# A change to a kernel

A Trainium2 kernel in raw Bass. Each change is traced through the code before it is run; then its result is given, and at the end why.

## The inputs

From the reference program:

~~~python
kernel_name = 'mk_adaln_d2_jaxref_r8_4f40ed'
~~~

The reference program's inputs, by name, type and shape:

~~~text
L0_attn_x: float32 [16, 512, 128]
L0_attn_w_attn: float32 [128, 384]
L0_attn_w_proj: float32 [128, 128]
L0_ffn_W_r: float32 [128, 128]
L0_ffn_W_k: float32 [128, 128]
L0_ffn_W_v: float32 [128, 128]
L0_ffn_mu_r: float32 [128]
L0_ffn_mu_k: float32 [128]
L0_c: float32 [16, 128]
L0_wmod: float32 [128, 768]
L1_attn_Wq: float32 [128, 128]
L1_attn_Wk: float32 [128, 128]
L1_attn_Wv: float32 [128, 128]
L1_attn_Wg: float32 [128, 128]
L1_attn_Wo: float32 [128, 128]
L1_attn_gn_w: float32 [128]
L1_attn_gn_b: float32 [128]
L1_ffn_Wqkv: float32 [384, 128]
L1_ffn_bqkv: float32 [384]
L1_ffn_Wo: float32 [128, 128]
L1_ffn_bo: float32 [128]
L1_ffn_g1: float32 [128]
L1_ffn_be1: float32 [128]
L1_ffn_g2: float32 [128]
L1_ffn_be2: float32 [128]
L1_ffn_Wg: float32 [8, 128]
L1_ffn_W1: float32 [8, 128, 512]
L1_ffn_b1: float32 [8, 512]
L1_ffn_W2: float32 [8, 512, 128]
L1_ffn_b2: float32 [8, 128]
L1_c: float32 [16, 128]
L1_wmod: float32 [128, 768]
~~~

## The kernel

This version passes the check below. Parts that the changes do not touch are left out, as marked.

~~~python
from contextlib import ExitStack
import concourse.bass as bass
from concourse import mybir
F32 = mybir.dt.float32
I32 = mybir.dt.int32
U32 = mybir.dt.uint32
ALU = mybir.AluOpType
ACT = mybir.ActivationFunctionType
AX = mybir.AxisListType
B, T, C = 16, 512, 128
P = 128
TPB = T // P
NT = B * TPB
H, D = 16, 8
# ... lines 15 to 18 left out
E, DF = 8, 512
FC = DF // P
SLOTS = 71
CAP = B * T + P
# ... lines 23 to 30 left out
def wait(e, sem, value):
    if isinstance(value, int) and value <= 0:
        return
    e.wait_ge(sem, value)
def prologue(nc, A, K):
    with ExitStack() as ctx:
# ... lines 37 to 64 left out
        def diagonals(e, g, done):
            if g >= 2:
                e.wait_ge(wg_ps, g - 1)
            e.tensor_tensor(diag[:, g % 2, :, :], K.ident[:, :].unsqueeze(1).to_broadcast([P, 4, P]),
                            gates[:, g // 4, 4 * (g % 4):4 * (g % 4) + 4].unsqueeze(2).to_broadcast([P, 4, P]),
                            ALU.mult).then_inc(done, 1)
        with nc.Block() as block:
            @block.sync
            def _(sp):
                sp.dma_start(craw[0:16, :], A["L0_c"]).then_inc(s_c, 16)
                sp.dma_start(craw[16:32, :], A["L1_c"]).then_inc(s_c, 16)
                sp.dma_start(K.ident[:, :], A["k_ident"]).then_inc(ident_in, 16)
# ... lines 77 to 85 left out
            def _(act):
# ... lines 87 to 96 left out
                act.dma_start(K.blk[:, :, :], A["k_blk"].rearrange("p (h j) -> p h j", h=H)).then_inc(s_tab, 16)
# ... lines 98 to 102 left out
                for g in range(3):
                    n = min(4, 11 - 4 * g)
                    act.wait_ge(wt_ps, g + 1)
                    act.activation(K.W[:, 4 * g:4 * g + n, :].rearrange("p a b -> p (a b)"), ps[2 + g][:, 0:n * P],
                                   ACT.Copy).then_inc(wt_done, 1)
                act.wait_ge(wt_ps, 4)
                act.activation(K.wg8[:, :], ps[5][:, 0:E], ACT.Copy).then_inc(wt_done, 1)
                for g in range(12):
                    act.wait_ge(wg_ps, g + 1)
                    act.activation(K.wgate[:, g // 4, 4 * (g % 4):4 * (g % 4) + 4, :].rearrange("p a b -> p (a b)"),
                                   ps[6 + g % 2][:, :], ACT.Copy).then_inc(wg_done, 1)
            @block.tensor
            def _(pe):
                pe.wait_ge(s_c, 32)
                pe.wait_ge(ident_in, 16)
                pe.transpose(ps[0][:, 0:32], craw[:, :], K.ident[0:32, 0:32]).then_inc(csT, 1)
# ... lines 119 to 129 left out
                for i in range(11):
# ... lines 131 to 133 left out
                    else:
                        mm = pe.transpose(o, raw[:, i, :], K.ident[:, :])
                    if i % 4 == 3 or i == 10:
                        mm.then_inc(wt_ps, 1)
                pe.transpose(ps[5][:, 0:E], raw8[:, :], K.ident[0:E, 0:E]).then_inc(wt_ps, 1)
# ... lines 139 to 162 left out
            def _(v):
# ... lines 164 to 199 left out
                for n in range(48, NT):
# ... lines 201 to 203 left out
def finish_stats_vector(v, K, var_ready, std_ready, rstd_ready, part=0, n=slice(0, NT)):
# ... lines 205 to 219 left out
def finish_stats_scalar(act, K, var_ready, std_ready, rstd_ready, part=0, n=slice(0, NT)):
# ... lines 221 to 223 left out
def tile_stats(v, K, x, n, done):
    v.bn_stats(K.bn[:, ds(n, 1), :].rearrange("p a f -> p (a f)"), x[:, ds(n, 1), :].rearrange("p a f -> p (a f)"))\
     .then_inc(done, 1)
def attention(nc, A, K, layer):
    J = 9 if layer == 0 else 8
    SC = D * J
    NP = NT // 2
    heads = [(0, 6), (6, 11), (11, 16)]
    sh, scl = (SA0, CA0) if layer == 0 else (SA1, CA1)
    K.cleared = sorted(nc.released_uncleared_semaphores)
    with ExitStack() as ctx:
        sb = lambda n, s, d=F32: ctx.enter_context(nc.sbuf_tensor(f"a{layer}_{n}", s, d))
        sem = lambda n: ctx.enter_context(nc.semaphore(f"a{layer}_{n}"))
        pb = lambda n: ctx.enter_context(nc.psum_tensor(f"a{layer}_{n}", [P, 512], F32))
        pS = [pb(f"pS{c}") for c in range(3)]
        pR, pT, pQ, pI, pO = pb("pR"), pb("pT"), pb("pQ"), pb("pI"), pb("pO")
        xn = sb("xn", [P, TPB, P])
        hT = sb("hT", [P, TPB * P])
        qk = sb("qk", [P, 2, TPB, P])
        vv = sb("vv", [P, TPB, H, J])
        kv = sb("kv", [P, TPB, H, J, D])
        tt = sb("tt", [P, TPB, H, J, D + 1])
        R = sb("R", [P, H, J])
        qT = sb("qT", [P, P])
        nd = sb("nd", [P, 2, H, J])
        rec = pO[:, 256:256 + 2 * H]
        y = sb("y", [P, 2, P])
        yT = sb("yT", [P, 2, P])
        if layer == 0:
            ea = sb("ea", [P, 2, 2 * P])
            eb = sb("eb", [P, 2, 2 * P])
            den = pO[:, 256 + 2 * H:256 + 4 * H]
            wqkv = K.wqkv0[:, :]
        else:
            ra = sb("ra", [P, 2, 2 * P])
            rb = sb("rb", [P, 2, 2 * P])
            gate = [K.wgate[:, 0, 4 * s:4 * s + 4, :].rearrange("p a f -> p (a f)") for s in range(3)]
            sq = sb("sq", [P, 2, P])
            vs = sb("vs", [P, 2 * H])
            sd = sb("sd", [P, 2 * H])
            yaff = sb("yaff", [P, 2 * P])
            wqkv = K.W[:, W_Q1:W_V1 + 1, :].rearrange("p a b -> p (a b)")
        var_ready, std_ready, rstd_ready = sem("var"), sem("std"), sem("rstd")
        half_done, tab_in = sem("half_done"), sem("tab_in")
        xn_ready, xn_T, hT_ready = sem("xn_ready"), sem("xn_T"), sem("hT_ready")
        qkv_ps, v_ready, e_ready, qk_ready = sem("qkv_ps"), sem("v_ready"), sem("e_ready"), sem("qk_ready")
        ones_set, relu_done = sem("ones_set"), sem("relu_done")
        gate_ps, gate_ready, rope_read, rope_b = sem("gate_ps"), sem("gate_ready"), sem("rope_read"), sem("rope_b")
        kv_ready, u_done, t_done, red_done = sem("kv_ready"), sem("u_done"), sem("t_done"), sem("red_done")
        p_done, r_ready, q_T, qT_ready = sem("p_done"), sem("r_ready"), sem("q_T"), sem("qT_ready")
        inter_ps, inter_ready = sem("inter_ps"), sem("inter_ready")
        den_done, rec_done, y_ready, y_T, yT_ready = (sem("den_done"), sem("rec_done"), sem("y_ready"),
                                                      sem("y_T"), sem("yT_ready"))
# ... lines 277 to 284 stand in the diff
            return t[:, ds(n, 1), :].rearrange("p a f -> p (a f)")
        def column(t, n):
            return t[:, ds(n, 1)]
        def pair(b, u, d):
            if isinstance(b, int) and not 0 <= 2 * b + u + d < NP:
                return None
            return b + (u + d) // 2, (u + d) % 2
        def known(b, d):
            return not isinstance(b, int) or b + d < B
        def qk_count(b, t):
            return 4 * b + t + 1 if layer == 0 else 2 * b + t // 2 + 1
        def act_normalise(act, b, t):
            wait(act, xn_T, 4 * b - 3 + t)
            act.activation(xn[:, t, :], tile(K.X, 4 * b + t), ACT.Identity, bias=column(K.nmr, 4 * b + t),
                           scale=column(K.rstd, 4 * b + t)).then_inc(xn_ready, 1)
        def pe_transpose_x(pe, b):
            for t in range(TPB):
                pe.wait_ge(xn_ready, 4 * b + t + 1)
                if t == 0:
                    wait(pe, hT_ready if layer == 0 else gate_ready, b)
                pe.transpose(pT[:, t * P:(t + 1) * P], xn[:, t, :], K.ident[:, :]).then_inc(xn_T, 1)
        def act_modulate(act, b):
            act.wait_ge(xn_T, 4 * b + 4)
            wait(act, qkv_ps, 4 * b)
            if layer == 1:
                wait(act, gate_ps, b)
            act.activation(hT[:, :], pT[:, :], ACT.Identity, bias=column(K.mod[:, sh, :], b),
                           scale=column(K.mod[:, scl, :], b)).then_inc(hT_ready, 1)
        def bank_of(b, t, start):
            return (pQ, pO, pI, pR)[t] if start else pQ
        def pe_qkv(pe, b, t, start=False):
            m = 4 * b + t
            pe.wait_ge(hT_ready, b + 1)
# ... lines 318 to 324 stand in the diff
            pQ = bank_of(b, t, start)
            act.wait_ge(qkv_ps, m + 1)
            wait(act, kv_ready, 2 * b - 2 + t // 2 + 1)
            if t < 3:
                wait(act, p_done, 3 * b - 3 + t + 1)
            act.activation(vv[:, t, :, 0:D], pQ[:, 2 * P:3 * P].rearrange("p (h j) -> p h j", h=H),
                           ACT.Copy).then_inc(v_ready, 1)
            if layer == 0:
                wait(act, e_ready, m - 1)
                act.activation(ea[:, t % 2, :], pQ[:, 0:2 * P], ACT.Relu, scale=-1.0).then_inc(relu_done, 1)
                act.wait_ge(relu_done, m + 1)
                wait(act, qk_ready, m - 1)
                act.activation(eb[:, t % 2, :], ea[:, t % 2, :], ACT.Exp, scale=-1.0).then_inc(e_ready, 1)
        def slot_free(e, b, t):
            wait(e, kv_ready, 2 * b - 2 + t // 2 + 1)
            wait(e, t_done, 3 * (4 * b + t - 3))
            wait(e, p_done, 3 * b - 3 + min(t + 1, 3))
            if t > 0:
                wait(e, q_T, 3 * b - 3 + t)
        def vec_qk(v, b, t, start=False):
            m = 4 * b + t
            pQ = bank_of(b, t, start)
            if layer == 0:
                v.wait_ge(e_ready, m + 1)
                v.wait_ge(v_ready, m + 1)
                slot_free(v, b, t)
                two = lambda a: a.rearrange("p (a f) -> p a f", a=2)
                v.scalar_tensor_tensor(out=qk[:, :, t, :], in0=two(pQ[:, 0:2 * P]), scalar=1.0,
                                       in1=two(eb[:, t % 2, :]), op0=ALU.add, op1=ALU.max).then_inc(qk_ready, 1)
            else:
                v.wait_ge(v_ready, m + 1)
                wait(v, qk_ready, 2 * b + t // 2)
                v.tensor_tensor(ra[:, t % 2, :], pQ[:, 0:2 * P], K.rope_c[:, t, :], ALU.mult).then_inc(rope_b, 1)
                pv = pQ[:, 0:2 * P].rearrange("p (g u i) -> p g u i", u=2, i=D // 2)
                rv = rb[:, t % 2, :].rearrange("p (g u i) -> p g u i", u=2, i=D // 2)
                sv = K.rope_s[:, t, :].rearrange("p (g u i) -> p g u i", u=2, i=D // 2)
                v.tensor_tensor(rv[:, :, 0, :], pv[:, :, 1, :], sv[:, :, 0, :], ALU.mult).then_inc(rope_b, 1)
                v.tensor_tensor(rv[:, :, 1, :], pv[:, :, 0, :], sv[:, :, 1, :], ALU.mult).then_inc(rope_read, 1)
        def pool_rope(pool, b, u):
# ... lines 364 to 366 left out
            slot_free(pool, b, t + 1)
            four = lambda r: r[:, :, :].rearrange("p t (a f) -> p a t f", a=2)
            pool.tensor_tensor(qk[:, :, t:t + 2, :], four(ra), four(rb), ALU.add).then_inc(qk_ready, 1)
        def pool_kv(pool, b, u):
            n, t = 2 * b + u, 2 * u
            pool.wait_ge(qk_ready, qk_count(b, t + 1))
            pool.wait_ge(v_ready, 4 * b + t + 2)
            wait(pool, u_done, 6 * (n - 1))
            kk = qk[:, 1, t:t + 2, :].rearrange("p t (h i) -> p (t h) i", h=H)
            rows = vv[:, t:t + 2, :, :].rearrange("p t h j -> p (t h) j")
            pool.tensor_tensor(kv[:, t:t + 2, :, :, :].rearrange("p t h j i -> p (t h) j i"),
                               kk.unsqueeze(2).to_broadcast([P, 2 * H, J, D]),
                               rows.unsqueeze(3).to_broadcast([P, 2 * H, J, D]), ALU.mult).then_inc(kv_ready, 1)
        def pe_states(pe, b, t):
            n = 4 * b + t
            pe.wait_ge(kv_ready, 2 * b + t // 2 + 1)
            flat = kv[:, t, :, :, :].rearrange("p h j i -> p (h j i)")
            for c, (h0, h1) in enumerate(heads):
# ... lines 385 to 394 stand in the diff
            wait(pe, r_ready, 3 * b + t)
            pe.wait_ge(v_ready, 4 * b + t + 1)
# ... lines 397 to 421 stand in the diff
                mm = pe.matmul(pO[:, k * P:(k + 1) * P], yT[:, k, :], tile(K.wgate[:, 0 if layer == 0 else 2, :, :], b),
                               start=True, stop=True)
            mm.then_inc(proj_ps, 1)
        def act_inter(act, b, t):
            n = 4 * b + t
            act.wait_ge(inter_ps, 3 * b + t)
            wait(act, red_done, n - 3)
            act.activation(tt[:, t, :, :, D], pI[:, 0:H * J].rearrange("p (h j) -> p h j", h=H),
# ... lines 430 to 446 stand in the diff
        def pool_gate(pool, b, u, slot):
            n = 2 * b + u
            pool.wait_ge(aff_done, n + 1)
            pool.wait_ge(gate_ready, b + 1)
            wait(pool, proj_ps, n)
            pool.tensor_tensor(yT[:, :, :].rearrange("p a f -> p (a f)"), yaff[:, :],
                               gate[slot][:, 2 * u * P:2 * (u + 1) * P], ALU.mult).then_inc(yT_ready, 1)
        def vec_product(v, b, t, c):
            n = 4 * b + t
            h0, h1 = heads[c]
            q = qk[:, 0, t, :].rearrange("p (h i) -> p h i", h=H)
            wait(v, red_done, n - 3)
            v.wait_ge(u_done, 3 * n + c + 1)
            v.tensor_tensor(tt[:, t, h0:h1, :, 0:D],
                            pS[c][:, 0:(h1 - h0) * SC].rearrange("p (h j i) -> p h j i", i=D, j=J),
                            q[:, h0:h1, :].unsqueeze(2).to_broadcast([P, h1 - h0, J, D]),
                            ALU.mult).then_inc(t_done, 1)
        def vec_state(v, b, t):
            v.wait_ge(p_done, 3 * b + t + 1)
            wait(v, inter_ps, 3 * b + t)
            v.tensor_tensor(R[:, :, :], pR[:, 0:H * J].rearrange("p (h j) -> p h j", h=H), K.blk[:, :, 0:J],
# ... lines 468 to 473 left out
        def vec_sum(v, b, t):
# ... lines 475 to 478 left out
            if t > 0:
                v.wait_ge(inter_ready, 3 * b + t)
                rows = D + 1
            wait(v, y_ready, 2 * b + t // 2)
# ... lines 483 to 496 left out
            act.wait_ge(var_done, n + 1)
            wait(act, rec_done, n)
            act.activation(sd[:, :], vs[:, :], ACT.Sqrt, bias=K.eps[:, 0:1], scale=1.0 / D).then_inc(sd_done, 1)
        def vec_var(v, b, u):
            n = 2 * b + u
            v.wait_ge(sq_done, n + 1)
            wait(v, sd_done, n)
            v.tensor_reduce(vs[:, :], sq[:, :, :].rearrange("p t (h j) -> p (t h) j", h=H), AX.X, ALU.add)\
             .then_inc(var_done, 1)
        def vec_rec(v, b, u):
            n = 2 * b + u
            wait(v, y_ready, n)
            if layer == 0:
                v.wait_ge(den_done, n + 1)
                v.reciprocal(rec, den).then_inc(rec_done, 1)
            else:
                v.wait_ge(sd_done, n + 1)
                v.reciprocal(rec, sd[:, :]).then_inc(rec_done, 1)
# ... lines 515 to 521 stand in the diff
        def vec_residual(v, b, u):
            n = 2 * b + u
            v.wait_ge(proj_ps, n + 1)
            wait(v, x_done, n)
            x = K.X[:, ds(4 * b + 2 * u, 2), :].rearrange("p a f -> p (a f)")
            v.tensor_tensor(x, pO[:, 0:2 * P], x, ALU.add).then_inc(x_done, 1)
        def vec_stats(v, b, u, k):
            v.wait_ge(x_done, 2 * b + u + 1)
            tile_stats(v, K, K.X, 4 * b + 2 * u + k, bn_done)
        def act_gate(act, b, slot):
            act.wait_ge(gate_ps, b + 1)
            wait(act, yT_ready, 2 * b - 4)
            act.activation(gate[slot], pT[:, :], ACT.Silu).then_inc(gate_ready, 1)
            act.preload_act_table_set("sqrt_and_others")
        def pe_gate(pe, b):
            pe.wait_ge(hT_ready, b + 1)
            pe.matmul(pT[:, :], K.W[:, W_G1, :], hT[:, :], start=True, stop=True).then_inc(gate_ps, 1)
# ... lines 539 to 569 stand in the diff
            if cur:
                if u == 0 and known(b, 1):
# ... lines 572 to 599 stand in the diff
            late = last and known(last[0], 1) and (last[0] + 1, 2 * last[1] + 1)
            if cur:
                vec_product(v, b, ta, 0)
            if layer == 0 and done:
                vec_stats(v, *done, 0)
            if layer == 1 and late:
                vec_qk(v, *late)
            if cur:
# ... lines 608 to 638 stand in the diff
                    vec_state(v, b, tb)
            if last:
                if layer == 1:
# ... lines 642 to 656 stand in the diff
                pe_transpose_x(pe, 0)
                for t in range(TPB):
                    pe_qkv(pe, 0, t, start=True)
                if layer == 1:
                    pe_gate(pe, 0)
                pe_states(pe, 0, 0)
                pe_transpose_x(pe, 1)
                pe.wait_ge(v_ready, 4)
                pe.wait_ge(qk_free, 4)
                for b in range(2):
                    for u in range(2):
                        pe_step(pe, b, u, first=(b == 0 and u == 0))
                with pe.Fori(2, B - 2) as b:
                    pe_step(pe, b, 0)
                    pe_step(pe, b, 1)
                for b in range(B - 2, B + 2):
                    for u in range(2):
                        pe_step(pe, b, u)
            @block.scalar
            def _(act):
                finish_stats_scalar(act, K, var_ready, std_ready, rstd_ready)
                act.wait_ge(ones_set, 1)
                for t in range(TPB):
                    act_normalise(act, 0, t)
                act_modulate(act, 0)
                for t in range(TPB):
                    act_qkv(act, 0, t, start=True)
                for t in range(TPB):
                    act_normalise(act, 1, t)
                if layer == 1:
                    act_gate(act, 0, 0)
# ... lines 688 to 690 left out
                if layer == 0:
                    with act.Fori(2, B - 2) as b:
                        act_step(act, b, 0, 0)
                        act_step(act, b, 1, 0)
                else:
                    with act.Fori(0, (B - 4) // 3) as i:
# ... lines 697 to 699 left out
                for b in range(B - 2, B + 1):
                    for u in range(2):
                        act_step(act, b, u, b, more=False)
                if layer == 1:
                    finish_stats_scalar(act, K, var_ready, std_ready, rstd_ready, 1, slice(0, 8))
            @block.vector
            def _(v):
                v.memset(vv[:, :, :, :], 1.0).then_inc(ones_set, 1)
                finish_stats_vector(v, K, var_ready, std_ready, rstd_ready)
                for t in range(TPB):
                    vec_qk(v, 0, t, start=True)
# ... lines 711 to 713 left out
                with v.Fori(2, B - 1) as b:
                    vec_step(v, b, 0)
                    vec_step(v, b, 1)
                for b in range(B - 1, B + 2):
# ... lines 718 to 720 left out
                if layer == 1:
# ... lines 722 to 724 left out
                    v.wait_ge(bn_done, 8)
                    finish_stats_vector(v, K, var_ready, std_ready, rstd_ready, 1, slice(0, 8))
            @block.gpsimd
            def _(pool):
                if layer == 1:
                    clear_semaphores(pool, K.cleared)
                    pool.tensor_tensor(K.gw[:, :], K.rows[:, 2, :], K.tab[:, 2, :], ALU.mult).then_inc(gw_ready, 1)
                    pool_rope(pool, 0, 0)
                pool_kv(pool, 0, 0)
                for b in range(2):
                    for u in range(2):
                        pool_step(pool, b, u, b)
                if layer == 0:
                    with pool.Fori(2, B - 2) as b:
                        pool_step(pool, b, 0, 0)
                        pool_step(pool, b, 1, 0)
                else:
                    with pool.Fori(0, (B - 4) // 3) as i:
# ... lines 743 to 749 stand in the diff
            def _(sp):
                if layer == 0:
                    row = lambda v: v.rearrange("(a n) -> a n", a=1)
                    sp.dma_start(K.rope_c[:, :, :], A["k_rope_c"].rearrange("(t p) n -> p t n", p=P)).then_inc(tab_in, 16)
                    sp.dma_start(K.rope_s[:, :, :], A["k_rope_s"].rearrange("(t p) n -> p t n", p=P)).then_inc(tab_in, 16)
                    sp.dma_start(K.mask[:, :], A["k_mask"]).then_inc(tab_in, 16)
                    for i, v in enumerate(("g1", "be1", "g2", "be2")):
                        sp.dma_start(K.rows[:, i, :], row(A["L1_ffn_" + v]).to_broadcast([P, P])).then_inc(tab_in, 16)
                    sp.dma_start(K.w1[:, :, 0:DF], A["L1_ffn_W1"].rearrange("e d f -> d e f")).then_inc(tab_in, 16)
                    sp.dma_start(K.w2[:, :, :, :], A["L1_ffn_W2"].rearrange("e (c p) f -> p e c f", p=P)).then_inc(tab_in, 16)
                    sp.dma_start(K.w1[:, :, DF + FC:], A["L1_ffn_b2"].rearrange("(a e) f -> a e f", a=1)
                                 .to_broadcast([P, E, P])).then_inc(tab_in, 16)
                    sp.wait_ge(tab_in, 10 * 16)
                if layer == 1:
                    by_batch = A["xs"].rearrange("(t p b) f -> b p t f", p=P, t=TPB)
                    by_group = A["xs"].rearrange("(g n p) f -> g p n f", p=P, n=4)
                    with sp.Fori(0, B - 1) as b:
                        sp.wait_ge(x_done, 2 * b + 2)
                        sp.dma_start(by_batch[ds(b, 1), :, :, :].rearrange("o p t f -> (o p) t f"),
                                     K.X[:, ds(4 * b, 4), :]).then_inc(x_out, 16)
                    for t in range(TPB):
                        sp.wait_ge(x_done, 2 * (B - 1) + t // 2 + 1)
                        sp.dma_start(by_batch[B - 1, :, t, :], K.X[:, 4 * (B - 1) + t, :]).then_inc(x_out, 16)
                        if t == 0:
                            sp.wait_ge(x_out, 16 * B)
                            for g in range(4):
                                sp.dma_start(K.X[:, 4 * g:4 * g + 4, :], by_group[g]).then_inc(x_back, 16)
                    sp.wait_ge(x_out, 16 * (B + 3))
                    sp.wait_ge(x_back, 4 * 16)
                    sp.wait_ge(gw_ready, 1)
def token_shift_ffn(nc, A, K):
    with ExitStack() as ctx:
        sb = lambda n, s, d=F32: ctx.enter_context(nc.sbuf_tensor(f"f_{n}", s, d))
        sem = lambda n: ctx.enter_context(nc.semaphore(f"f_{n}"))
        pb = lambda n: [ctx.enter_context(nc.psum_tensor(f"f_{n}{i}", [P, 512], F32)) for i in range(2)]
# ... lines 785 to 803 left out
        def act_normalise(act, b):
            for t in range(TPB):
                wait(act, xn_T, 4 * b - 3 + t)
                act.activation(xn[:, t, :], K.X[:, ds(4 * b + t, 1), :].rearrange("p a f -> p (a f)"), ACT.Identity,
                               bias=K.nmr[:, ds(4 * b + t, 1)], scale=K.rstd[:, ds(4 * b + t, 1)]).then_inc(xn_ready, 1)
# ... lines 809 to 813 left out
        def pe_h(pe, b, p):
            for t in range(TPB):
# ... lines 816 to 818 left out
                pe.transpose(pT[p][:, t * P:(t + 1) * P], xn[:, t, :], K.ident[:, :]).then_inc(xn_T, 1)
# ... lines 820 to 873 left out
        def vec_stats(v, b):
            for t in range(TPB):
                tile_stats(v, K, K.X, 4 * b + t, bn_done)
        def vec_residual(v, b, p):
            v.wait_ge(vm_ready, b + 1)
            x = K.X[:, ds(4 * b, 4), :].rearrange("p a f -> p (a f)")
            v.tensor_tensor(x, pV[p][:, :], x, ALU.add).then_inc(x_done, 1)
        def pe_rows(pe):
            pe.wait_ge(prep_set, 2)
            for e in range(E):
                at = 32 * (e % 4)
                pe.matmul(pV[e // 4][at:at + 32, :], be1[:, 0:32], K.w1[:, e, 0:DF], start=True, stop=True,
                               skip_group_check=True)
            pe.transpose(cols_ps[0][:, 0:P], K.bo[:, :], K.ident[:, :]).then_inc(rows_ps, 1)
# ... lines 888 to 892 left out
        def pe_columns(pe):
            pe.wait_ge(rows_ready, 3)
            for k in range(2):
                for c in range(FC):
                    pe.transpose(cols_ps[k][:, c * P:(c + 1) * P], b1_rows[:, k, c * P:(c + 1) * P], K.ident[:, :])
            pe.wait_ge(prep_in, 2 * 16)
            pe.transpose(b1_ps, b1_raw[:, :], K.ident[0:E * FC, 0:E * FC])
            pe.matmul(wgc_ps, mean[:, :], wg1[:, :], start=True, stop=True)
            pe.matmul(c8_ps, be1[:, :], K.wg8[:, :], start=True, stop=True)
            pe.transpose(wo_ps, K.W[:, W_FO, :], K.ident[:, :])
# ... lines 903 to 928 left out
        def there(b):
            return not isinstance(b, int) or 0 <= b < B
        def pe_step(pe, s, p):
# ... lines 932 to 937 left out
            if isinstance(s, int) and s == 1:
                pe.wait_ge(router_done, 3)
        def act_step(act, s, p):
# ... lines 941 to 946 left out
            if there(s + 3):
                act_normalise(act, s + 3)
        def vec_step(v, s, p):
# ... lines 950 to 953 left out
            if there(s - 2):
                vec_stats(v, s - 2)
            if there(s - 1):
                vec_residual(v, s - 1, 1 - p)
# ... lines 958 to 962 left out
        def run(e, step, between=None):
# ... lines 964 to 967 left out
            with e.Fori(1, B // 2 - 2) as i:
                step(e, 2 * i, 0)
                step(e, 2 * i + 1, 1)
            for s in range(B - 4, B + 1):
                step(e, s, s % 2)
        with nc.Block() as block:
# ... lines 974 to 981 left out
            def _(act):
                finish_stats_scalar(act, K, var_ready, std_ready, rstd_ready)
                act_normalise(act, 0)
                act_h(act, 0, 0)
                act_normalise(act, 1)
                act_h(act, 1, 1)
                act_normalise(act, 2)
                run(act, act_step)
            @block.vector
            def _(v):
# ... lines 992 to 997 left out
                v.wait_ge(x_done, B)
                vec_stats(v, B - 1)
# ... lines 1000 to 1015 left out
def attend_and_route(nc, A, K, slot_row, expert):
    G = NT // 4
    left = sorted(set(nc.released_uncleared_semaphores) - set(K.cleared))
    UG, RG, VG = 7, 6, 5
    with ExitStack() as ctx:
        sb = lambda n, s, d=F32: ctx.enter_context(nc.sbuf_tensor(f"m_{n}", s, d))
        sem = lambda n: ctx.enter_context(nc.semaphore(f"m_{n}"))
        pb = lambda n: ctx.enter_context(nc.psum_tensor(f"m_{n}", [P, 512], F32))
        pT, pq, pk, pS, pO = (pb(n) for n in ("pT", "pq", "pk", "pS", "pO"))
        rows_ps = ctx.enter_context(nc.psum_tensor("m_rows_ps", [P, 3 * 512], F32))
        four = lambda at: rows_ps[:, at:at + 4 * PE_].rearrange("p (t f) -> p t f", f=PE_)
        pv, pU = four(512 - 3 * PE_), four(1024 - PE_)
        pos, sums = rows_ps[:, 0:8 * E].rearrange("p (e n) -> p e n", e=E), rows_ps[:, 8 * E:9 * E]
        rc, lg, first = pS[:, 0:16], pS[:, 64:64 + 8 * E].rearrange("p (n e) -> p n e", e=E), pS[:, 128:136]
# ... lines 1030 to 1035 left out
        hT, qT = sb("hT", [P, 4 * P]), sb("qT", [P, 2, 4 * P])
# ... lines 1037 to 1047 left out
        q_ready, kc_ready, v_ready = sem("q_ready"), sem("kc_ready"), sem("v_ready")
# ... lines 1049 to 1053 left out
        before, ones, steps = (sb(n, [P, P]) for n in ("before", "ones", "steps"))
        tie, caps, ids = sb("tie", [P, E]), sb("caps", [P, E]), sb("ids", [P, NT])
# ... lines 1056 to 1080 left out
        pair = lambda r: span(r, RG)
# ... lines 1082 to 1125 left out
        def pe_T(pe, g):
            pe.wait_ge(h_ready, g + 1)
            wait(pe, hT_ready, g)
            for t in range(4):
                mm = pe.transpose(pT[:, t * P:(t + 1) * P], U[:, 4 * (g % UG) + t, :], K.ident[:, :])
            mm.then_inc(h_T, 1)
        def act_hT(act, g):
            act.wait_ge(h_T, g + 1)
            wait(act, v_ps, g)
            act.activation(hT[:, :], pT[:, :], ACT.Copy).then_inc(hT_ready, 1)
# ... lines 1136 to 1141 left out
        def pe_v(pe, g):
# ... lines 1143 to 1145 left out
            wait(pe, v_ready, g)
# ... lines 1147 to 1149 left out
        def act_q(act, g):
            act.wait_ge(q_ps, g + 1)
            wait(act, s_ps, g - 1)
            act.activation(qT[:, g % 2, :], pq[:, :], ACT.Identity, bias=K.cols[:, BQ:BQ + 1]).then_inc(q_ready, 1)
# ... lines 1154 to 1164 left out
        def act_v(act, g):
# ... lines 1166 to 1168 left out
            act.activation(v_[:, g % VG, :, :], pv, ACT.Copy).then_inc(v_ready, 1)
        def pe_scores(pe, g):
# ... lines 1171 to 1178 left out
            for t in range(4):
                for c in range(4):
                    at = t * P + 32 * c
                    mm = pe.matmul(pS[32 * c:32 * c + 32, t * P:(t + 1) * P].rearrange("p (h s) -> p h s", h=FH),
                                   qT[:, g % 2, at:at + 32], kx[:, g % 2, :, at:at + 32], start=False, stop=True,
# ... lines 1184 to 1224 left out
        def pe_values(pe, g):
            pe.wait_ge(ax_in[g % 2], 64 * (g // 2 + 1))
            pe.wait_ge(v_ready, g + 1)
            wait(pe, oT_ready, g)
            for t in range(4):
                for hd in range(FH):
                    at = t * P + 32 * hd
                    mm = pe.matmul(pO[32 * hd:32 * hd + 32, t * P:(t + 1) * P].rearrange("p (c s) -> p c s", c=4),
                                   v_[:, g % VG, t, 32 * hd:32 * hd + 32], ax[:, g % 2, :, at:at + 32],
# ... lines 1234 to 1239 left out
        def pe_out(pe, g):
            pe.wait_ge(oT_ready, g + 1)
            pe.wait_ge(v_ready, min(g + 4, G))
# ... lines 1243 to 1253 left out
        def vec_logits(v, g):
            v.wait_ge(w_ps, g + 1)
            v.wait_ge(v_ready, g + 1)
# ... lines 1257 to 1259 left out
        def vec_stats(v, g):
            v.wait_ge(u_ready, g + 1)
            wait(v, var_done, 4 * g)
            for t in range(4):
                v.bn_stats(ubn[:, t, :], S[:, 4 * (g % RG) + t, 0:P]).then_inc(bn_done, 1)
# ... lines 1265 to 1270 left out
        def act_places(act, g):
# ... lines 1272 to 1275 left out
            act.activation(S[:, ring(g), TO], ids[:, 4 * g:4 * g + 4], ACT.Copy).then_inc(place_done, 1)
        def act_rstd(act, r):
# ... lines 1278 to 1282 left out
            act.activation(S[:, pair(r), RS], uln[:, 0:n], ACT.Exp, scale=-0.5).then_inc(rstd_done, 1)
        def vec_choose(v, link, r):
# ... lines 1285 to 1293 left out
            v.scalar_tensor_tensor(out=S[:, pair(r), MR], in0=umv[:, half(r), 0], scalar=-1.0, in1=S[:, pair(r), RS],
                                   op0=ALU.mult, op1=ALU.mult).then_inc(mr_done, 1)
            link(v.tensor_tensor(lgn, raw[:, half(r), :], by_e(S[:, pair(r), RS], n), ALU.mult))
# ... lines 1297 to 1300 left out
            link(v.tensor_reduce(first[:, 0:n], lgn, AX.X, ALU.max))
            link(v.tensor_tensor(mine, ties, by_e(first[:, 0:n], n), ALU.is_equal))
# ... lines 1303 to 1312 left out
        def vec_dest(v, link, r):
            n, at = tiles(r), 4 * (groups(r)[0] % 2)
# ... lines 1315 to 1323 left out
            v.tensor_copy(dest[:, groups(r)[0] // 2 % 2, at:at + n], posf[:, 0:n]).then_inc(dest_ready, 1)
            if r < G // 2:
                link(v.tensor_copy(hot[:, :, 0], upto[:, :, 8]))
        def write_pad(q, e):
            at = q.value_load(pad_at[0:1, e:e + 1], min_val=0, max_val=E * CAP - P)
            q.dma_start(A["ys"][ds(at, P), :], pad).then_inc(pads_out, 16)
        def pool_row(pool, g, t):
# ... lines 1331 to 1338 left out
            at = 4 * (g % 2) + t
            pool.indirect_dma_start(out=A["ys"], out_offset=bass.IndirectOffsetOnAxis(ap=dest[:, g // 2 % 2, at:at + 1], axis=0),
# ... lines 1341 to 1362 left out
        def act_step(act, s):
# ... lines 1364 to 1390 left out
            if 0 <= s - RG < SLOTS - NT:
                at = E * CAP + P * (s - RG)
                act.dma_start(A["ys"][at:at + P, :], A["k_pad"]).then_inc(pads_out, 16)
# ... lines 1394 to 1399 left out
        def vec_step(v, s, link):
            if there(s - 2):
                vec_u(v, s - 2)
                vec_logits(v, s - 2)
                vec_stats(v, s - 2)
# ... lines 1405 to 1460 left out
        def run(e, step, before={}):
# ... lines 1462 to 1465 left out
        with nc.Block() as block:
            @block.sync
            def _(sp):
# ... lines 1469 to 1492 left out
                sp.wait_ge(pads_out, 16 * (E + SLOTS - NT))
# ... lines 1494 to 1507 left out
            def _(v):
# ... lines 1509 to 1519 left out
                def after_step(k):
# ... lines 1521 to 1524 left out
                    v.memset(pad[:, TO:TO + 1], float(B * T)).then_inc(pads_ready, 1)
# ... lines 1526 to 1554 left out
def run_experts(nc, A, K, slot_row, expert, out):
    ROWS = 20
    with ExitStack() as ctx:
        sb = lambda n, s, d=F32: ctx.enter_context(nc.sbuf_tensor(f"x_{n}", s, d))
        sem = lambda n: ctx.enter_context(nc.semaphore(f"x_{n}"))
        pb = lambda n: ctx.enter_context(nc.psum_tensor(f"x_{n}", [P, 512], F32))
# ... lines 1561 to 1563 left out
        yT, w1, hT = sb("yT", [P, 2, P]), sb("w1", [P, 4, DF + FC + P]), sb("hT", [P, 2, DF])
# ... lines 1565 to 1569 left out
        y_T, yT_ready, w1_ready, h_ps, h_act, h_vec, z_ps = (
            sem(n) for n in ("y_T", "yT_ready", "w1_ready", "h_ps", "h_act", "h_vec", "z_ps"))
# ... lines 1572 to 1579 left out
        def sp_rows(sp, j):
            at = sp.value_load(slot_row[0:1, j:j + 1], min_val=0, max_val=E * CAP + P * (SLOTS - NT - 1))
# ... lines 1582 to 1585 left out
            sp.dma_start(yl[:, j % ROWS, :], A["ys"][ds(at, P), :]).then_inc(y_in[j % ROWS], 16)
        def act_yn(act, j):
            y_arrived(act, j)
            wait(act, y_T, j - 5)
# ... lines 1590 to 1593 left out
        def pe_T(pe, j):
            pe.wait_ge(yn_ready, j + 1)
            wait(pe, yT_ready, j - 1)
            pe.transpose(pT[j % 2][:, 0:P], yn[:, j % 6, :], K.ident[:, :]).then_inc(y_T, 1)
        def act_yT(act, j):
            act.wait_ge(y_T, j + 1)
            wait(act, h_ps, j - 1)
            act.activation(yT[:, j % 2, :], pT[j % 2][:, 0:P], ACT.Copy).then_inc(yT_ready, 1)
        def act_w1(act, j):
# ... lines 1603 to 1606 left out
            act.activation(w1[:, j % 4, :], K.w1[:, ds(e, 1), :].rearrange("p a f -> p (a f)"), ACT.Copy)\
# ... lines 1608 to 1616 left out
        def pe_h(pe, j):
            pe.wait_ge(yT_ready, j + 1)
# ... lines 1619 to 1621 left out
            for c in range(FC):
                p = (pA, pB)[c // 2][j % 2][:, (c % 2) * P:(c % 2 + 1) * P]
                mm = pe.matmul(p, w1[:, j % 4, c * P:(c + 1) * P], yT[:, j % 2, :], start=True, stop=True)
# ... lines 1625 to 1685 left out
        def pool_places(pool, r):
            n, at = min(4, SLOTS - 4 * r), 4 * r % ROWS
            for j in range(4 * r, 4 * r + n):
                y_arrived(pool, j)
            pool.tensor_copy(place[:, 4 * r:4 * r + n], yl[:, at:at + n, TO]).then_inc(place_ready, 1)
        def pool_scatter(pool, j):
            pool.wait_ge(o_ready, j + 1)
            pool.wait_ge(place_ready, j // 4 + 1)
            pool.indirect_dma_start(out=token_rows, out_offset=bass.IndirectOffsetOnAxis(ap=place[:, j:j + 1], axis=0),
                                    in_=o[:, j % 4, :], in_offset=None, bounds_check=B * T - 1, oob_is_err=False)\
                .then_inc(z_out[j % 4], 16)
        with nc.Block() as block:
# ... lines 1698 to 1723 left out
            def _(act):
# ... lines 1725 to 1728 left out
                act_yT(act, 0)
                act_yT(act, 1)
                act_h(act, 0)
                for j in range(SLOTS):
                    if j + 2 < SLOTS:
                        act_yT(act, j + 2)
# ... lines 1735 to 1768 left out
def constants():
# ... lines 1770 to 1777 left out
    k["k_pad"][:, TO] = B * T
# ... lines 1779 to 1781 left out
    k["k_blk"] = np.repeat((i[:, None] // D == np.arange(H)[None, :]).astype(np.float32), 9, axis=1)
# ... lines 1783 to 1787 left out
    gam = 1.0 - 2.0 ** (-5.0 - np.arange(H))
# ... lines 1789 to 1798 left out
    k["k_ids"] = (T * (i[:, None] % B) + i[:, None] // B + P // B * np.arange(NT)[None, :]).astype(np.float32)
# ... lines 1800 to 1807 left out
def build(nc, A, out):
    K = Kept()
    with ExitStack() as ctx:
        sb = lambda n, s, d=F32: ctx.enter_context(nc.sbuf_tensor(n, s, d))
        sem = lambda n: ctx.enter_context(nc.semaphore(n))
        K.X = sb("X", [P, NT, P])
        K.bn, K.diff, K.var, K.std = sb("bn", [P, NT, 6]), sb("diff", [P, NT]), sb("var", [P, NT]), sb("std", [P, NT])
        K.rstd, K.nmr, K.eps = sb("rstd", [P, NT]), sb("nmr", [P, NT]), sb("eps", [P, 1])
        K.ident, K.utri = sb("ident", [P, P]), sb("utri", [P, P])
        K.W = sb("W", [P, 11, P])
        K.wg8, K.cols, K.mod, K.tab = sb("wg8", [P, E]), sb("cols", [P, 10]), sb("mod", [P, 6, B]), sb("tab", [P, 3, P])
        K.gw = sb("gw", [P, P])
        K.bo, K.rows, K.mask = sb("bo", [P, P]), sb("rows", [P, 4, P]), sb("mask", [2, P + 32])
        K.kx, K.ax = sb("kx", [P, 2, FH, 4 * P]), sb("ax", [P, 2, 4, 4 * P])
        K.wv, K.wo, K.c8 = sb("wv", [P, PE_]), sb("wo", [P, PE_]), sb("c8", [P, E])
        K.w1, K.w2 = sb("w1", [P, E, DF + FC + P]), sb("w2", [P, E, FC, P])
        K.x_in = [sem(f"x_in{g}") for g in range(4)]
        with ExitStack() as early:
            sb2 = lambda n, s, d=F32: early.enter_context(nc.sbuf_tensor(n, s, d))
            K.wgate = sb2("wgate", [P, 3, B, P])
            K.wqkv0, K.wo1, K.cmat = sb2("wqkv0", [P, 3 * P]), sb2("wo1", [P, P]), sb2("cmat", [P, P])
            K.blk = sb2("blk", [P, H, 9])
# ... lines 1830 to 1843 left out
def kernel(**inputs):
# ... lines 1845 to 1856 left out
    A["xs"] = nc.dram_tensor("xs", (B * T, C), F32, kind="Internal").ap()
    A["ys"] = nc.dram_tensor("ys", (E * CAP + (SLOTS - NT) * P, ROW), F32, kind="Internal").ap()
    out = nc.dram_tensor("out_0_dram", (B, T, C), F32, kind="ExternalOutput").ap()
# ... lines 1860 to 1862 left out
~~~

## The check

Each version is built for the chip and then run in the instruction-level simulator with its race detector on. The run must end, and the outputs must be finite and agree with the reference within bounds. A version can fail by a data race, a semaphore race, a deadlock, NaN or inf, wrong values, a read of memory that it has not written, or a refusal by the build. The simulator fills memory that was never written with NaN and refuses most reads of bytes that still belong to an earlier tile.

## Change 1, to the kernel above

~~~diff
--- before.py
+++ after.py
@@ -277,8 +277,8 @@
         aff_done, sq_done, var_done, sd_done = sem("aff_done"), sem("sq_done"), sem("var_done"), sem("sd_done")
         proj_ps, x_done, bn_done, x_out = sem("proj_ps"), sem("x_done"), sem("bn_done"), sem("x_out")
         gw_ready, x_back = sem("gw_ready"), sem("x_back")
-        YT = H * J
-        QT = 3 * P
+        QT = H * J
+        YT = QT + P
         yT_read = yT_ready if layer == 0 else aff_done
         qk_free = qk_ready if layer == 0 else rope_read
         def tile(t, n):
@@ -318,7 +318,6 @@
             if not start:
                 wait(pe, v_ready, m)
                 wait(pe, qk_free, m)
-                wait(pe, qT_ready, 3 * b - 3 + t)
             pe.matmul(bank_of(b, t, start)[:, 0:3 * P], hT[:, t * P:(t + 1) * P], wqkv, start=True, stop=True).then_inc(qkv_ps, 1)
         def act_qkv(act, b, t, start=False):
             m = 4 * b + t
@@ -385,10 +384,12 @@
                 wait(pe, t_done, 3 * (n - 1) + c + 1)
                 pe.matmul(pS[c][:, 0:(h1 - h0) * SC], K.utri[:, :], flat[:, h0 * SC:h1 * SC],
                           start=True, stop=True).then_inc(u_done, 1)
+        def y_issued(b, t):
+            return 4 * b + t - 4 if layer == 0 else 2 * b + t // 2 - 2
         def pe_inter(pe, b, t):
             pe.wait_ge(qT_ready, 3 * b + t)
             pe.wait_ge(r_ready, 3 * b + t)
-            wait(pe, yT_read, 2 * b + t // 2 - (1 if t % 2 else 2))
+            wait(pe, yT_read, y_issued(b, t))
             pe.matmul(pI[:, 0:H * J], qT[:, :], R[:, :, :].rearrange("p h j -> p (h j)"),
                       start=True, stop=True).then_inc(inter_ps, 1)
         def pe_state_sum(pe, b, t):
@@ -397,25 +398,26 @@
             pe.matmul(pR[:, 0:H * J], qk[:, 1, t, :], vv[:, t, :, :].rearrange("p h j -> p (h j)"),
                       start=(t == 0), stop=True, skip_group_check=True).then_inc(p_done, 1)
         def pe_transpose_q(pe, b, t):
-            m = 4 * b + 4 + t - 1
-            if isinstance(b, int):
-                m = min(m, NT)
-            pe.wait_ge(v_ready, m)
             pe.wait_ge(qk_ready, qk_count(b, t))
-            pe.wait_ge(qk_free, m)
+            wait(pe, inter_ready, 3 * b + t - 1)
             wait(pe, qT_ready, 3 * b + t - 1)
-            pe.transpose(pQ[:, QT:QT + P], qk[:, 0, t, :], K.ident[:, :]).then_inc(q_T, 1)
-        def pe_transpose_y(pe, at, b, u):
-            n = 2 * at[0] + at[1]
-            pe.wait_ge(y_ready, n + 1)
-            wait(pe, yT_read, n)
-            wait(pe, inter_ready, min(3 * b + 2 * u, 3 * B) if isinstance(b, int) else 3 * b + 2 * u)
-            for k in range(2):
-                tr = pe.transpose(pI[:, YT + k * P:YT + (k + 1) * P], y[:, k, :], K.ident[:, :])
-            tr.then_inc(y_T, 1)
+            wait(pe, yT_read, y_issued(b, t - 1))
+            pe.transpose(pI[:, QT:QT + P], qk[:, 0, t, :], K.ident[:, :]).then_inc(q_T, 1)
+        def evacuated(pe, b, t):
+            wait(pe, inter_ready, min(3 * b + t, 3 * B) if isinstance(b, int) else 3 * b + t)
+            wait(pe, qT_ready, min(3 * b + t, 3 * B) if isinstance(b, int) else 3 * b + t)
+            wait(pe, yT_read, y_issued(b, t))
+        def pe_transpose_y(pe, at, b, t):
+            pe.wait_ge(y_ready, 2 * at[0] + at[1] + 1)
+            evacuated(pe, b, t)
+            if layer == 0:
+                pe.transpose(pI[:, YT:YT + P], y[:, t % 2, :], K.ident[:, :]).then_inc(y_T, 1)
+            else:
+                pe.transpose(pI[:, YT:YT + P], y[:, 0, :], K.ident[:, :])
+                pe.transpose(pI[:, YT + P:YT + 2 * P], y[:, 1, :], K.ident[:, :]).then_inc(y_T, 1)
         def pe_project(pe, b, u):
             n = 2 * b + u
-            pe.wait_ge(yT_ready, n + 1)
+            pe.wait_ge(yT_ready, 2 * n + 2 if layer == 0 else n + 1)
             wait(pe, x_done, n)
             pe.wait_ge(y_ready, min(n + 2, NP) if isinstance(b, int) else n + 2)
             for k in range(2):
@@ -430,17 +432,16 @@
                            ACT.Copy).then_inc(inter_ready, 1)
         def act_qT(act, b, t):
             act.wait_ge(q_T, 3 * b + t)
-            if known(b, 1):
-                act.wait_ge(qkv_ps, 4 * b + 4 + t)
             wait(act, inter_ps, 3 * b + t - 1)
-            act.activation(qT[:, :], pQ[:, QT:QT + P], ACT.Copy).then_inc(qT_ready, 1)
-        def act_yT(act, b, u):
+            act.activation(qT[:, :], pI[:, QT:QT + P], ACT.Copy).then_inc(qT_ready, 1)
+        def act_yT(act, b, u, k=0):
             n = 2 * b + u
-            act.wait_ge(y_T, n + 1)
             if layer == 0:
+                act.wait_ge(y_T, 2 * n + k + 1)
                 wait(act, proj_ps, n)
-                act.activation(yT[:, :, :].rearrange("p a f -> p (a f)"), pI[:, YT:YT + 2 * P], ACT.Copy).then_inc(yT_ready, 1)
+                act.activation(yT[:, k, :], pI[:, YT:YT + P], ACT.Copy).then_inc(yT_ready, 1)
             else:
+                act.wait_ge(y_T, n + 1)
                 wait(act, yT_ready, n)
                 act.activation(yaff[:, :], pI[:, YT:YT + 2 * P], ACT.Identity, bias=K.cols[:, GN_B:GN_B + 1],
                                scale=K.cols[:, GN_W:GN_W + 1]).then_inc(aff_done, 1)
@@ -515,7 +516,7 @@
         def vec_y(v, b, u):
             n = 2 * b + u
             v.wait_ge(rec_done, n + 1)
-            wait(v, y_T, n)
+            wait(v, y_T, 2 * n if layer == 0 else n)
             v.tensor_tensor(y[:, :, :].rearrange("p t (h j) -> p (t h) j", h=H),
                             nd[:, :, :, 0:D].rearrange("p t h j -> p (t h) j"),
                             rec.unsqueeze(2).to_broadcast([P, 2 * H, D]), ALU.mult).then_inc(y_ready, 1)
@@ -539,31 +540,34 @@
         def pe_step(pe, b, u, first=False):
             ta, tb = 2 * u, 2 * u + 1
             cur, back, out = pair(b, u, 0), pair(b, u, -2), pair(b, u, -3)
-            if cur and not first:
-                pe_states(pe, b, ta)
-            if out:
-                pe_project(pe, *out)
             if cur:
+                if not first:
+                    pe_states(pe, b, ta)
                 if ta > 0:
                     pe_inter(pe, b, ta)
                 pe_state_sum(pe, b, ta)
-                pe_transpose_q(pe, b, ta + 1)
                 if known(b, 1):
                     pe_qkv(pe, b + 1, ta)
-            if back:
-                pe_transpose_y(pe, back, b, u)
+            if out:
+                pe_project(pe, *out)
+            if cur and layer == 1 and u == 0 and known(b, 1):
+                pe_gate(pe, b + 1)
+            if back and layer == 0:
+                pe_transpose_y(pe, back, b, ta)
             if cur:
-                if layer == 1 and u == 0 and known(b, 1):
-                    pe_gate(pe, b + 1)
+                pe_transpose_q(pe, b, ta + 1)
                 pe_states(pe, b, tb)
                 pe_inter(pe, b, tb)
                 if tb < 3:
                     pe_state_sum(pe, b, tb)
-                    pe_transpose_q(pe, b, tb + 1)
                 if known(b, 1):
                     pe_qkv(pe, b + 1, tb)
                 if u == 1 and known(b, 2):
                     pe_transpose_x(pe, b + 2)
+            if back:
+                pe_transpose_y(pe, back, b, tb)
+            if cur and tb < 3:
+                pe_transpose_q(pe, b, tb + 1)
         def act_step(act, b, u, phase, more=True):
             ta, tb = 2 * u, 2 * u + 1
             cur, last, back = pair(b, u, 0), pair(b, u, -1), pair(b, u, -2)
@@ -572,28 +576,30 @@
                     act_modulate(act, b + 1)
                 if ta > 0:
                     act_inter(act, b, ta)
-                if more:
-                    act_normalise(act, b + 2, ta)
-                act_qT(act, b, ta + 1)
                 if known(b, 1):
                     act_qkv(act, b + 1, ta)
-            if back:
-                act_yT(act, *back)
+                act_qT(act, b, ta + 1)
+            if back and layer == 0:
+                act_yT(act, *back, 0)
+            if more:
+                act_normalise(act, b + 2, ta)
             if layer == 1 and last:
                 act_square(act, *last)
             if cur:
                 act_inter(act, b, tb)
-                if more:
-                    act_normalise(act, b + 2, tb)
             if layer == 1 and last:
                 act_sd(act, *last)
             if cur:
+                if known(b, 1):
+                    act_qkv(act, b + 1, tb)
                 if tb < 3:
                     act_qT(act, b, tb + 1)
-                if known(b, 1):
-                    act_qkv(act, b + 1, tb)
-                if layer == 1 and u == 0 and known(b, 1):
-                    act_gate(act, b + 1, (phase + 1) % 3)
+            if back:
+                act_yT(act, *back, 1)
+            if more:
+                act_normalise(act, b + 2, tb)
+            if cur and layer == 1 and u == 0 and known(b, 1):
+                act_gate(act, b + 1, (phase + 1) % 3)
         def vec_step(v, b, u):
             ta, tb = 2 * u, 2 * u + 1
             cur, last, out, done = pair(b, u, 0), pair(b, u, -1), pair(b, u, -3), pair(b, u, -4)
@@ -608,31 +614,31 @@
                 vec_product(v, b, ta, 1)
             if layer == 0 and late:
                 vec_qk(v, *late)
-            if out:
-                vec_residual(v, *out)
             if cur:
                 vec_product(v, b, ta, 2)
             if last:
                 vec_sum(v, last[0], 2 * last[1])
             if cur:
                 vec_state(v, b, ta)
+            if out:
+                vec_residual(v, *out)
             if last:
                 vec_sum(v, last[0], 2 * last[1] + 1)
+            if cur and known(b, 1):
+                vec_qk(v, b + 1, ta)
             if cur:
                 vec_product(v, b, tb, 0)
             if layer == 0 and last:
                 vec_den(v, *last)
             if cur:
                 vec_product(v, b, tb, 1)
-                if known(b, 1):
-                    vec_qk(v, b + 1, ta)
+            if layer == 0 and done:
+                vec_stats(v, *done, 1)
             if last:
                 if layer == 0:
                     vec_rec(v, *last)
                 else:
                     vec_var(v, *last)
-            if layer == 0 and done:
-                vec_stats(v, *done, 1)
             if cur:
                 vec_product(v, b, tb, 2)
                 if tb < 3:
@@ -642,15 +648,15 @@
                     vec_rec(v, *last)
                 vec_y(v, *last)
         def pool_step(pool, b, u, phase):
-            last, back, ahead = pair(b, u, -1), pair(b, u, -2), pair(b, u, 1)
+            last, out, ahead = pair(b, u, -1), pair(b, u, -3), pair(b, u, 1)
             if last:
                 pool_halve(pool, *last)
+            if layer == 1 and out:
+                pool_gate(pool, *out, (phase + (u - 3) // 2) % 3)
             if ahead:
                 if layer == 1:
                     pool_rope(pool, *ahead)
                 pool_kv(pool, *ahead)
-            if layer == 1 and back:
-                pool_gate(pool, *back, (phase - 1) % 3)
         with nc.Block() as block:
             @block.tensor
             def _(pe):
@@ -743,7 +749,7 @@
                         for k in range(3):
                             pool_step(pool, 3 * i + 2 + k, 0, 2 + k)
                             pool_step(pool, 3 * i + 2 + k, 1, 2 + k)
-                for b in range(B - 2, B + 1):
+                for b in range(B - 2, B + 2):
                     for u in range(2):
                         pool_step(pool, b, u, b)
             @block.sync
~~~

### Trace

1. The diff, hunk by hunk.
   - Offsets: `QT = H * J`, `YT = QT + P`. The q transpose moves from bank pQ to bank pI.
   - `pe_qkv`: drops its wait on qT_ready.
   - `pe_inter`, `pe_transpose_q`, new `evacuated` and `y_issued`, `pe_transpose_y`: pI is guarded by inter_ready, qT_ready and yT_read. Layer 0 transposes one y tile per call, so y_T and yT_ready count twice per pair.
   - `pe_project`, `act_qT`, `act_yT`, `vec_y`: counts follow, on yT and pI.
   - `pe_step`, `act_step`, `vec_step`, `pool_step`: reordered. `pool_gate` moves one step later, to `out`. The pool tail runs to B + 1.

2. Offsets within bank pI (512 fp32). In layer 0, H*J = 144, QT is 144 to 272, YT is 272, and one tile ends at 400. In layer 1, H*J = 128, QT ends at 256, and two tiles end at 512. Both fit one 2 KiB bank.

3. Does `pe_qkv` need the dropped qT_ready wait? It guarded the read of pQ by `act_qT`. That read is now `pI[:, QT:QT + P]`, so pQ holds only qkv. `wait(pe, v_ready, m)` and `wait(pe, qk_free, m)` cover ScalarE's and VectorE's reads of it. The wait is no longer needed.

4. At the start, tile 2's qkv lands in pI (`bank_of`). The q transpose lost its own v_ready and qk_free waits. `pe.wait_ge(v_ready, 4)` and `pe.wait_ge(qk_free, 4)` stand before the first `pe_step`, so pI has been read by then.

5. Can TensorE write pI while ScalarE reads it? The Trainium skill's PSUM page says that a TensorE write and a ScalarE read on one bank and quadrant collide even at disjoint columns. Take step (2,0), layer 0.
   - `pe_transpose_y(back, 2, 0)` waits for inter_ready 6, qT_ready 6 and yT_ready 4, which are all earlier reads.
   - `pe_transpose_q(2, 1)` follows with yT_ready 4 and does not wait for the y tile just written. ScalarE, however, runs `act_qT` first, which waits for q_T 7, and `act_yT` after it. Both transposes are complete before either read starts.
   - `pe_inter(2, 1)` waits for qT_ready 7 and yT_ready `y_issued(2,1)` = 5, so both reads are over.
   
   For tb, `evacuated` asks for inter_ready 7, and `pe_transpose_q(2, 2)` comes next. At the end, b = B has no q, and the counts are capped at 3B. The bank is ordered.

6. Layer 0 y counts. Pair n uses y_T values 2n + 1 and 2n + 2. `pe_project` waits for 2n + 2, and `vec_y` waits for 2n before it overwrites y. `act_yT` waits for proj_ps n before it rewrites yT. The counts agree.

7. Bank pO holds the projection as well as rec and den. `pe_project` waits for y_ready n + 2. `vec_residual(out)` still precedes `vec_rec(last)`, and in layer 0 `vec_den(last)`, on VectorE. Its own wait on proj_ps orders the new write after the projection. This closes for the printed accesses; the body of `vec_den` is left out.

8. Pool gate slots. For u = 0, `(u - 3) // 2` = -2, and for u = 1 it is -1, so the slot is the batch of `out` modulo 3, the slot that `act_gate` fills. `act_gate(b+1)` waits for yT_ready 2b - 2, which `pool_gate` of pair 2b - 3 supplies in pool step (b,0). The tail needs b = B + 1, because out for (B+1,0) is pair 2B - 1. The extended range supplies that. The body of `pool_halve` is left out, so its waits are not judged.

9. Do the reordered queues of TensorE and ScalarE fit together? For u = 1, TensorE's order after the change is:
   - `pe_qkv(pe, b + 1, tb)`
   - `pe_transpose_x(pe, b + 2)`, under `if u == 1 and known(b, 2)`
   - `pe_transpose_y(pe, back, b, tb)`
   
   ScalarE's order is `act_qkv(act, b + 1, tb)`, then `act_yT(act, *back, 1)`, then `act_normalise(act, b + 2, tb)`.

   First trip, step (0,1): back is `pair(0, 1, -2)`. 2*0 + 1 - 2 = -1, so it is None. There is no `act_yT`, the normalisation of tile 3 of batch 2 runs, and `pe_transpose_x(2)` gets its xn_ready 12. This trip passes.

   Next, step (1,0): back = (0,0). u = 0 has no `pe_transpose_x`, so `pe_transpose_y(tb=1)` follows `pe_qkv(2, 1)`. `act_yT` gets y_T 2, then `act_normalise(3, 1)` runs. This passes.

   Step (1,1): back = (0,1), so n = 1. TensorE reaches `pe_transpose_x(pe, 3)`, whose loop waits `pe.wait_ge(xn_ready, 4 * b + t + 1)`, that is 13, 14, 15 and 16. ScalarE supplied 13 and 14 in step (1,0), and 15 with `act_normalise(act, b + 2, ta)` in this step. The 16th comes from `act_normalise(3, 3)`, which stands after `act_yT(act, 0, 1, 1)`.
   
   That `act_yT` in layer 0 waits `act.wait_ge(y_T, 2 * n + k + 1)` = 4. So far y_T counts 1 and 2 from step (1,0), and 3 from `pe_transpose_y(..., ta)` in step (1,1). The fourth increment is `pe_transpose_y(pe, back, b, tb)`, behind `pe_transpose_x(3)` on TensorE.

10. Can either engine get past? Both waits sit on in-order instruction streams. The Trainium skill's PSUM page has ScalarE's queue as strict FIFO, and its TensorE page says matmuls start and complete in program order, with only weight loads pulled ahead. No other printed line increments xn_ready or y_T in this block. So TensorE waits for xn_ready 16 from ScalarE, and ScalarE waits for y_T 4 from TensorE.

11. Could left-out lines 688 to 690, ScalarE's first trips, avoid it? Even if they did, the middle trip has the same shape. In `act.Fori(2, B - 2)` with u = 1, back always exists, `more` keeps its default, and tile 3 is normalised after the same `act_yT`. TensorE's `Fori(2, B - 2)` has `known(b, 2)` true. Before the change the normalisation of tb stood right after `act_inter(act, b, tb)`, ahead of any wait on that later y transpose.

12. Forecast. The new sharing of pI appears fully ordered, and the steps before (1,1) show no race. The cycle in step 9 depends on no timing and arises in layer 0, the first attention block. The run should stop there, with TensorE and ScalarE each holding the increment the other needs.

Verdict before the run: it deadlocks (chance of passing: 3 in 100).

### Result

The version deadlocked.

~~~text
DeadlockException: Deadlock detected!
simulate(): machine quiescent with 8 timeline(s) still parked — deadlock:
  Core 0: PE waits for ACT, ACT waits for PE.
  The program has branches, so an instruction said to be still to come may never run.
  Core 0: PE is stuck at I-598 (Matmult, kernel.py:305): a0_xn_ready (Sem133) is 15 and must be >= 16. ACT I-1268 (Activation, kernel.py:298) would add 1, but comes 2 instructions after I-1265, where ACT is stuck; 4 more instructions would add to it.
  Core 0: ACT is stuck at I-1265 (EventSemaphore, just before kernel.py:442): a0_y_T (Sem159) is 3 and must be >= 4. PE I-603 (Matmult, kernel.py:414) would add 1, but comes 3 instructions after I-598, where PE is stuck; 16 more instructions would add to it.
  Core 0: PL is stuck at I-2317 (EventSemaphore, just before kernel.py:376): a0_qk_ready (Sem139) is 11 and must be >= 12. DVE I-1848 (TensorScalarPtr, kernel.py:351) would add 1, but comes 18 instructions after I-1792, where DVE is stuck; 4 more instructions would add to it.
  Core 0: SP is stuck at I-2393 (EventSemaphore, just before kernel.py:1019): barrier_Pool_Activation_PE_DVE_SP_release (Sem97) is 0 and must be >= 1. PL I-2396 (EventSemaphore, just before kernel.py:1008) would add 4, but comes 25 instructions after I-2317, where PL is stuck; 4 more instructions would add to it.
  Core 0: DVE is stuck at I-1792 (TensorTensor, kernel.py:520): a0_y_T (Sem159) is 3 and must be >= 4. PE I-603 (Matmult, kernel.py:414) w
~~~

## Trying a fix

Step 9 found this. TensorE at `a0_xn_ready` 15 of 16 is `pe_transpose_x(3)`; ScalarE at `a0_y_T` 3 of 4 is `act_yT(0, 1, 1)`, and VectorE holds there too. The repair must put `pe_transpose_y(tb)` before `pe_transpose_x`, matching ScalarE's new order.

~~~diff
--- before.py
+++ after.py
@@ -563,10 +563,10 @@
                 if known(b, 1):
                     pe_qkv(pe, b + 1, tb)
-                if u == 1 and known(b, 2):
-                    pe_transpose_x(pe, b + 2)
             if back:
                 pe_transpose_y(pe, back, b, tb)
             if cur and tb < 3:
                 pe_transpose_q(pe, b, tb + 1)
+            if cur and u == 1 and known(b, 2):
+                pe_transpose_x(pe, b + 2)
         def act_step(act, b, u, phase, more=True):
             ta, tb = 2 * u, 2 * u + 1
~~~

`pe_transpose_y` for tb needs only y_ready from an earlier step and reads of pI that ScalarE makes before `act_yT`. It then supplies y_T 4, ScalarE normalises tile 3, and `pe_transpose_x` gets xn_ready 16 before the next step's `act_modulate` needs xn_T. No count or space changes. The remaining risk is a hidden fault in layer 1 or in the left-out bodies, such as `pool_halve` and `vec_den`. Chance of passing: 85 in 100.

The patched version passed the check.

The run confirms that the patched order of TensorE ends the cycle and that no further fault shows in the simulator; the patched version was not run on a chip. The patch cures the fault and adds no wait. It gives up issuing `pe_transpose_x` ahead of the second y transpose, so the transposes of x now stand behind the waits of `pe_transpose_y`. ScalarE's new order stays. The try says that the repair "must" move `pe_transpose_y` for tb ahead of `pe_transpose_x`, which is too strong: with `act_normalise(act, b + 2, tb)` ahead of `act_yT(act, *back, 1)` on ScalarE, xn_ready 16 would no longer stand behind y_T 4, and this cycle would be broken as well.

## Why change 1 failed

The rule that decides is that each engine runs its own stream in order, so an increment behind a wait cannot help to satisfy that wait. The cycle comes from the orders that `pe_step` and `act_step` write. Before the change, `act_yT(act, *back)` also stood ahead of the tb normalisation, but TensorE issued its one `pe_transpose_y` ahead of `pe_transpose_x`. A chip would hang as well, because the cycle needs no particular timing.

The trace in hindsight. The forecast was right. Step 9 decided it, and its counts and step 10's cycle hold when recounted.

One sentence is false, at the end of step 11: it says that before the change the tb normalisation stood "ahead of any wait on that later y transpose". The old `act_step` called `act_yT(act, *back)`, with its wait on y_T, ahead of `act_inter(act, b, tb)` and so ahead of the tb normalisation. What made the old order safe was the order on TensorE. The forecast does not rest on that sentence. The pair counts of step 8 hold when recounted.

Step 7 left `vec_den` open and step 8 left `pool_halve` open; step 11 allowed for the left-out first trips of ScalarE, and the message shows that they did run into the cycle. The patched version settles the doubts of steps 7 and 8 for the simulator only.

To carry over. When a change reorders calls in per-engine step functions, pair each wait with its increment across the engines, in each kind of step that the optional calls make, the first with all of them present included. Then check that the waits close no cycle, in which every engine of the cycle holds the increment that another needs behind its own wait. One increment behind another engine's wait is harmless as long as no such cycle closes.
